# A change to a kernel

A Trainium2 kernel in raw Bass. Each change is traced through the code before it is run; then its result is given, and at the end why.

## The inputs

The reference program's inputs, by name, type and shape:

~~~text
L0_attn_a_hidden_states: float32 [2, 1024, 256]
L0_attn_a_Wq: float32 [256, 256]
L0_attn_a_bq: float32 [256]
L0_attn_a_Wk: float32 [256, 256]
L0_attn_a_bk: float32 [256]
L0_attn_a_Wv: float32 [256, 256]
L0_attn_a_bv: float32 [256]
L0_attn_a_Wo: float32 [256, 256]
L0_attn_a_bo: float32 [256]
L0_attn_b_wq: float32 [256, 256]
L0_attn_b_wk: float32 [256, 64]
L0_attn_b_wv: float32 [256, 64]
L0_attn_b_wo: float32 [256, 256]
L0_ffn_w_gate: float32 [256, 1024]
L0_ffn_w_up: float32 [256, 1024]
L0_ffn_w_down: float32 [1024, 256]
~~~

## The kernel

This version passes the check below. Parts that the changes do not touch are left out, as marked.

~~~python
from contextlib import ExitStack
import concourse.bass as bass
from concourse import mybir
F32 = mybir.dt.float32
BF16 = mybir.dt.bfloat16
F32R = mybir.dt.float32r
ALU = mybir.AluOpType
ACT = mybir.ActivationFunctionType
AX = mybir.AxisListType
P = 128
BATCH, SEQ, D = 2, 1024, 256
TOKENS = BATCH * SEQ
TILES = TOKENS // P
BT = SEQ // P
DK = D // P
HEADS, HD = 32, 8
KV_HEADS = 8
WINDOW = 128
MASK = -10000000000.0
SCALE = 1.0 / float(HD) ** 0.5
EPS = 1e-5
INNER = 1024
BANK = 512
HALF = SEQ // BANK
GH = 4
GPB = HEADS // GH
GROUPS = BATCH * GPB
PARTS = 3
BLOCKS = 6
RUNS = ((0, 3), (3, 2), (5, 1))
ROWS = HD * BLOCKS
PAR = 64
UNITS = HALF * BT
CHUNKS = GH * BT
CPH = CHUNKS // HALF
LAG = 2
TILE_AT = 10
SHIFT = 3
TURN = 5
LEAD = CHUNKS - 2 * SHIFT
PRING = 4
CH = TOKENS // BANK
CT = BANK // P
BAND_AT = 7 * P
AREA = 23552
TWO_ONES = (1.0019378662109375, -1.0058441162109375)
VW = 32
def masked_blocks(unit):
    qh, kt = divmod(unit, BT)
    return [(kind, kt + kind - qh * (BANK // P)) for kind in (0, 1)
            if kt + kind < BT and (kt + kind) // (BANK // P) == qh]
def chunk_of(c):
    qh, r = divmod(c, CPH)
    head, qt = divmod(r, BT // HALF)
    return qh, head, qt
EVENTS = GH * UNITS + 2 * HALF
POOL_BANKS = (6, 0, 1, 7)
def freed_by(a, g):
    return EVENTS * (GROUPS * a + g)
def exp_event(a, g, u, head, ahead=True):
    start = isinstance(g, int) and g == 0 and u < LAG
    return freed_by(a, g) + GH * u + head + start + (u >= LAG) + (u >= BT + LAG) + (u >= TURN) + (
        u >= BT + TURN and ahead)
def turn_event(a, g, qh):
    if qh:
        return freed_by(a, g) + GH * TURN + 1
    if isinstance(g, int) and g == 0:
        return freed_by(a, 0)
    return freed_by(a, g) - EVENTS + GH * (BT + TURN) + 3
def ctx_event(a, g, qh):
    if qh == 0:
        return freed_by(a, g) + GH * (BT + LAG) + 2
    if isinstance(g, int) and g == GROUPS - 1:
        return freed_by(a, GROUPS) - 1
    return freed_by(a, g) + EVENTS + GH * LAG
def share_banks():
    taken = [("ctx", 0, 0), ("turn", 0, 0)]
    freed = {("turn", 0, 0): turn_event(0, 0, 0)}
    for g in range(GROUPS):
# ... lines 80 to 90 left out
        for qh in range(HALF):
            freed["ctx", g, qh] = ctx_event(0, g, qh)
            if g or qh:
                freed["turn", g, qh] = turn_event(0, g, qh)
    order = sorted(freed, key=freed.get)
# ... lines 96 to 106 left out
BANK_OF, NEEDS = share_banks()
MASKED_UNITS = [u for u in range(UNITS) if masked_blocks(u)]
MPG = len(MASKED_UNITS)
def hybrid_kernel(nc, x_in, wq_a, bq_a, wk_a, bk_a, wv_a, bv_a, wo_a, bo_a,
                  wq_b, wk_b, wv_b, wo_b, w_gate, w_up, w_down, out):
    ctx = ExitStack()
    with ctx:
        def sb(name, shape, dt=F32):
            return ctx.enter_context(nc.sbuf_tensor(name, shape, dt))
        def sem(name):
            return ctx.enter_context(nc.semaphore(name))
        def dram(name, shape, dt):
            return nc.dram_tensor(name, shape, dt, kind="Internal").ap()
        q_stacks = dram("q_stacks", (GROUPS, GH, HD, BLOCKS, SEQ), BF16)
        k_stacks = dram("k_stacks", (GROUPS, GH, HD, BLOCKS, SEQ), BF16)
        k_stacks_b = dram("k_stacks_b", (GROUPS, HD, BLOCKS, SEQ), BF16)
        q_stacks_b = dram("q_stacks_b", (GROUPS, GH, HD, BLOCKS, SEQ), BF16)
        max_rows = dram("max_rows", (2, HALF, 2, PARTS, GH // 2 * BANK), BF16)
        ctx_rows = [dram(f"ctx_rows{a}", (GROUPS, GH, VW, SEQ), F32) for a in range(2)]
        inv_rows = [dram(f"inv_rows{a}", (BATCH, HEADS, SEQ), F32) for a in range(2)]
        x = sb("x", [P, TILES, D])
        xn = sb("xn", [P, BT, D])
        band_out = xn[:].rearrange("p (s t) d -> p s (t d)", s=2)
        xnT_at = nc.sbuf_base
# ... lines 131 to 150 left out
        vsb_b = sb("vsb_b", [P, GROUPS, BT, HD])
        mneg = sb("mneg", [P, HALF, CPH])
        mres1 = sb("mres1", [P, HALF, CPH])
        mres2 = sb("mres2", [P, HALF, CPH])
        nought = sb("nought", [P, HALF, CPH])
        mparts = sb("mparts", [P, HALF, 2, PARTS, CPH // 2], BF16)
        k_max_b = sb("k_max_b", [P, 2, BANK], BF16)
        mT = sb("mT", [CPH * PARTS, HALF, P], BF16)
        sums_at = nc.sbuf_base
        sums = sb("sums", [P, BATCH, 2 * P])
        isums = sb("isums", [P, BATCH, 2 * P])
        area_at = nc.sbuf_base
        area = sb("area", [P, AREA])
        def carve(at, shape, dt):
            n = 1
            for size in shape:
                n *= size
            end = at + n * (4 if dt == F32 else 2) // 4
            assert end <= AREA, end
            v = area[:, at:end]
            if dt != F32:
                v = v.bitcast(dt)
            names = "abcd"[:len(shape)]
            return v.rearrange("p (" + " ".join(names) + ") -> p " + " ".join(names),
                               **dict(zip(names, shape))), end
        probs, at = carve(0, [PRING, GH, BANK], F32)
        ctx_sb, at = carve(at, [HALF, BANK], F32)
        k_max, at = carve(at, [2, GH, BANK], BF16)
        k_st_at = at
        k_st, at = carve(at, [2, GH // 2, SEQ], BF16)
        vaug_at = at
        vaug, at = carve(at, [2, BT, GH, VW], F32)
        q_st_at = at
        q_st, at = carve(at, [2, GH // 2, SEQ], BF16)
        at = q_st_at + GH * SEQ
        q_max_at = at
        q_max, at = carve(at, [2, GH, SEQ], BF16)
        q_max_end = at
        hid, at = carve(0, [2, INNER // P, BANK], F32)
        gated, at = carve(at, [2, BANK], F32)
        mag, at = carve(at, [4, BANK], F32)
        wins, at = carve(at, [6, BANK], BF16)
        tally, at = carve(at, [4, BANK], BF16)
        tally2, at = carve(at, [4, BANK], BF16)
        assert at <= q_st_at
        parts_low, at = carve(0, [4, PARTS, SEQ], BF16)
        resid_low, at = carve(at, [2, BANK], F32)
        assert at <= k_st_at
        parts_mid, at = carve(PRING * GH * BANK, [2, PARTS, SEQ], BF16)
        assert at <= k_st_at
        parts_top, at = carve(q_st_at + GH * SEQ // 2, [1, PARTS, SEQ], BF16)
        parts_high, at = carve(q_st_at, [2, PARTS, SEQ], BF16)
        assert at <= q_max_at
        resid = [[resid_low[:, i] for i in range(2)],
                 [wqkvo[i][:].rearrange("p k n -> p (k n)") for i in range(2)]]
        ctxn, at = carve(q_max_at, [2, DK, BANK], F32)
        inv, at = carve(at, [2, DK, BANK], F32)
        assert at <= q_max_end
        xn_b, at = carve(q_max_at + GH * SEQ // 2, [BT, D], F32)
        assert at <= q_max_end
        parts_far, at = carve(q_max_at + GH * SEQ // 2, [1, PARTS, SEQ], BF16)
        parts = ([parts_low[:, i] for i in range(4)] + [parts_high[:, i] for i in range(2)]
                 + [parts_mid[:, i] for i in range(2)] + [parts_top[:, 0], parts_far[:, 0]])
        def over(name, at, shape):
            return nc.alloc_sbuf_tensor_at(name, shape, F32R, offset=at)
        wg_hi = over("wg_hi", vsb_at, [P, DK, INNER // P, P])
        wg_lo = over("wg_lo", vsb_at + 4 * DK * INNER, [P, DK, INNER // P, P])
        CHUNK_BYTES = 4 * DK * BANK
# ... lines 219 to 226 left out
        def xn_of(k, c):
            return xn_b if k == 2 and c >= 2 else xn
        psum = ctx.enter_context(nc.psum_tensor("psum", [P, 8, BANK], F32))
# ... lines 230 to 232 left out
        wf_loaded = sem("wf_loaded")
        bias_loaded = sem("bias_loaded")
        lead_stored = sem("lead_stored")
        stacks_stored = [sem(f"stacks_stored{i}") for i in range(10)]
        max_loaded = [sem(f"max_stack_loaded{i}") for i in range(2)]
        st_loaded = [sem(f"stack_loaded{i}") for i in range(2)]
        mrow_stored = sem("mrow_stored")
        mrow_loaded = sem("mrow_loaded")
        ctx_stored = sem("ctx_stored")
        sums_loaded = sem("sums_loaded")
        inv_stored = sem("inv_stored")
        ctx_loaded = [sem(f"ctx_loaded{i}") for i in range(2)]
        out_stored = sem("out_stored")
        const_ready = sem("const_ready")
        const_step, ones_set, vaug_set = sem("const_step"), sem("ones_set"), sem("vaug_set")
# ... lines 248 to 256 left out
        mT_ready, bank_freed = sem("mT_ready"), sem("bank_freed")
        st_ready, masked, pv_done = (sem(s) for s in ("st_ready", "masked", "pv_done"))
        isums_ready, ctxn_ready, o_ready = sem("isums_ready"), sem("ctxn_ready"), sem("o_ready")
        mask_started, max_started = sem("mask_started"), sem("max_started")
# ... lines 261 to 264 left out
        QUARTERS = [
# ... lines 266 to 268 left out
        PCH = [2 * len(q) for q in QUARTERS]
        PBASE = [0, BATCH * PCH[0]]
        VCH = [BT // 2, 1]
        VBASE = [0, BATCH * VCH[0]]
        def v_bank(a, b, v):
            if a:
                return 7 if b else 4
            return 4 + v if b == 0 and v < V_EARLY else 6 + v % 2
        ORDER = [[(0, 0), (1, 0), (0, 1), (1, 1), (2, 0), (3, 0), (2, 1), (3, 1)],
                 [(0, 0), (1, 0), (2, 0), (0, 1), (1, 1), (2, 1)]]
        def proj_bank(a, b, i):
            if a == 1 and b == 0:
                return 6 + i % 2
            if a == 1:
                return (0, 1, 2, 0, 1, 0)[i]
            return i % 2 if b else i % 4
        def turned_banks(k, c):
            if k == 2 and c == 3:
                return (0, 1)
            if k % 2 and c == 3:
                return (4, 5)
            return (2, 3) if (k == 2 and c == 2) or (k % 2 and c == 0) else (6, 7)
        O_BANKS = [(2, 3), (4, 5), (6, 7), (6, 7)]
        SD = 16 * len(RUNS)
        NQ = [len(q) for q in QUARTERS]
        QBASE = [0, BATCH * NQ[0]]
        w_a = [[wqkvo[0], wqkvo[1], wqkvo[2], wqkvo[3]], [wqo_b[0], wkv_b[0], wkv_b[1], wqo_b[1]]]
        STACK_DMAS = 64
        V_EARLY = 2
        V_CHUNKS = [(1, 5, CPH + 1, CPH + 3, CPH + 5, CPH + 7), (CPH + 3, CPH + 5, CPH + 7, CPH + 8)]
        V_TILES = BT // len(V_CHUNKS[1])
        P_CHUNKS = [range(0, CPH, 2), range(CPH + 2, CPH + 8, 2)]
        P_FIRST = [0, HALF + 1]
        def in_feed(a, g, c):
            return a == 1 and isinstance(g, int) and g == 0 and c < CPH
        def max_bank(a, g, c):
            return 6 if in_feed(a, g, c) else 2 + 2 * (c % 2)
        def turn_bank(a, g, qh):
            return 6 if in_feed(a, g, CPH * qh) else BANK_OF["turn", g, qh]
        SLOT = [0, 1, 2, 3, 0, 1, 2, 3] + [4, 5, 9, 6, 7, 8]
        def stored(slot, pairs):
            return SD * SLOT[:pairs].count(slot)
        def loads(G, buf):
            return STACK_DMAS // 2 * (G - buf) + STACK_DMAS
        block = ctx.enter_context(nc.Block())
        @block.sync
        def _(sp):
            def load_x(c):
                b, half = divmod(c, HALF)
                sp.dma_start(x[:, c * CT:(c + 1) * CT, :],
                             x_in[b, half * BANK:(half + 1) * BANK].rearrange("(t p) d -> p t d", p=P)
                             ).then_inc(x_loaded[c], 16)
# ... lines 321 to 333 left out
            def load_weights_b():
                for w, src in zip((*wqo_b, *wkv_b), (wq_b, wo_b, wk_b, wv_b)):
                    sp.dma_start(w[:], src.rearrange("(k p) n -> p k n", p=P)).then_inc(w_loaded[1], 16)
            def load_dense_weights():
                for w, src in zip(w_raw, (w_gate, w_up)):
                    sp.dma_start(w, src.rearrange("(k p) n -> p k n", p=P)).then_inc(wf_loaded, 16)
                sp.dma_start(wd[:].rearrange("p (h r) n -> p h r n", h=2),
                             w_down.rearrange("(h p r) n -> p h r n", h=2, r=4)).then_inc(wf_loaded, 16)
# ... lines 342 to 358 left out
            def split_whole(a, b, j):
                sp.wait_ge(lo_done, PBASE[a] + b * PCH[a] + ORDER[a].index((j, 1)) + 1)
# ... lines 361 to 378 left out
            def store_first_stacks():
                for j in range(2):
                    split_whole(0, 0, j)
                    store_rows(0, 0, j, 0, GH * HD, lead_stored)
                sp.wait_ge(lead_stored, 2 * SD)
                load_max_stack(0, 0, 0)
                for j in range(2):
                    store_rows(0, 0, j, GH * HD, P, stacks_stored[SLOT[j]])
            def load_max_rows(a, g, buf):
                for row_half in range(2):
                    lo = PAR * row_half
                    qs = (q_stacks, q_stacks_b)[a]
                    sp.dma_start(q_max[lo:lo + ROWS, buf, :, :],
                                 qs[g].rearrange("a d k t -> (d k) a t")).then_inc(max_loaded[buf], 16)
                    keys = slice(row_half * BANK, (row_half + 1) * BANK)
                    if a == 0:
                        sp.dma_start(k_max[lo:lo + ROWS, buf, :, :],
                                     k_stacks[g, :, :, :, keys].rearrange(
                                         "a d k t -> (d k) a t")).then_inc(max_loaded[buf], 16)
                    else:
                        sp.dma_start(k_max_b[lo:lo + ROWS, buf, :],
                                     k_stacks_b[g, :, :, keys].rearrange("d k t -> (d k) t")
                                     ).then_inc(max_loaded[buf], 16)
            def load_st_rows(a, g, buf):
                for par in range(2):
                    lo = PAR * par
                    qs = (q_stacks, q_stacks_b)[a]
                    sp.dma_start(q_st[lo:lo + ROWS, buf, :, :],
                                 qs[g, par::2].rearrange("a d k t -> (d k) a t")).then_inc(st_loaded[buf], 16)
                    if a == 0:
                        sp.dma_start(k_st[lo:lo + ROWS, buf, :, :],
                                     k_stacks[g, par::2].rearrange("a d k t -> (d k) a t")).then_inc(st_loaded[buf], 16)
                    else:
                        sp.dma_start(k_st[lo:lo + ROWS, buf, 0, :],
                                     k_stacks_b[g].rearrange("d k t -> (d k) t")).then_inc(st_loaded[buf], 16)
            def load_max_stack(a, g, buf):
                if not isinstance(g, int) or g >= 2 or a:
                    sp.wait_ge(max_ready, CHUNKS * (GROUPS * a + g - 1))
                load_max_rows(a, g, buf)
            def load_st_stack(a, g, buf):
                if not isinstance(g, int) or g >= 2 or a:
                    sp.wait_ge(st_ready, GH * UNITS * (GROUPS * a + g - 1))
                load_st_rows(a, g, buf)
            def move_max(a, g, buf, qh):
                n = HALF * (GROUPS * a + g) + qh
                sp.wait_ge(bank_freed, turn_event(a, g, qh) + 1)
                if not isinstance(g, int) or n >= 4:
                    sp.wait_ge(mrow_loaded, 32 * (n - 3))
                sp.dma_start(max_rows[buf, qh].rearrange("a c (i t) -> (a c i) t", t=P),
                             mT[:, qh, :]).then_inc(mrow_stored, 16)
                sp.wait_ge(mrow_stored, 16 * (n + 1))
                for par in range(2):
                    lo = PAR * par + ROWS
                    sp.dma_start(q_st[lo:lo + PARTS, buf, :, qh * BANK:(qh + 1) * BANK],
                                 max_rows[buf, qh, par].rearrange("c (i t) -> c i t", i=GH // 2)
                                 ).then_inc(mrow_loaded, 16)
            def store_ctx(a, g, qh):
                sp.wait_ge(bank_freed, ctx_event(a, g, qh) + 1)
                sp.dma_start(ctx_rows[a][g, :, :, qh * BANK:(qh + 1) * BANK], ctx_sb[:, qh, :]).then_inc(ctx_stored, 16)
            def group(a, g, buf, first=False, ahead=2):
                if ahead >= 1:
                    load_st_stack(a, g + 1, 1 - buf)
                else:
                    store_inverses(a, 0)
                if not first:
                    store_ctx(a, g - 1, 1)
                move_max(a, g, buf, 1)
                if ahead == 2:
                    load_max_stack(a, g + 2, buf)
                elif ahead == 1:
                    sp.wait_ge(max_ready, CHUNKS * (GROUPS * a + g + 1))
                    for c in range(HALF):
                        load_ctx(a, c)
                else:
                    sp.wait_ge(max_ready, CHUNKS * GROUPS * (a + 1))
                    sp.wait_ge(inv_stored, 16 * (BATCH * a + 1))
                    for c in range(HALF):
                        load_inv(a, c)
                store_ctx(a, g, 0)
                if ahead >= 1:
                    move_max(a, g + 1, 1 - buf, 0)
            def stored_all(a, batches):
                n = QBASE[a] + batches * NQ[a]
                for i in sorted(set(SLOT[QBASE[a]:n])):
                    sp.wait_ge(stacks_stored[i], stored(i, n))
            def load_sums(a, b):
                sp.dma_start(sums[:, b, :],
                             ctx_rows[a][b * GPB:(b + 1) * GPB, :, HD, :].rearrange(
                                 "g i (s c) -> g i s c", c=2 * P)).then_inc(sums_loaded, 16)
            def store_inverses(a, b):
                sp.wait_ge(isums_ready, BATCH * a + b + 1)
                sp.dma_start(inv_rows[a][b].rearrange("h (s c) -> h s c", c=2 * P),
                             isums[:, b, :]).then_inc(inv_stored, 16)
            def load_ctx(a, c):
                b, qh = divmod(c, HALF)
                for m in range(DK):
                    g0 = b * GPB + m * (GPB // DK)
                    sp.dma_start(ctxn[:, c % 2, m, :],
                                 ctx_rows[a][g0:g0 + GPB // DK, :, 0:HD, qh * BANK:(qh + 1) * BANK]
                                 ).then_inc(ctx_loaded[c % 2], 16)
            def load_inv(a, c):
                b, qh = divmod(c, HALF)
                hs = HEADS // DK
                for m in range(DK):
                    sp.dma_start(inv[:, c % 2, m, :],
                                 inv_rows[a][b, m * hs:(m + 1) * hs, qh * BANK:(qh + 1) * BANK].rearrange(
                                     "h (o t) -> h o t", o=1).to_broadcast((hs, HD, BANK))
                                 ).then_inc(ctx_loaded[c % 2], 16)
            for a in range(2):
# ... lines 488 to 505 left out
                if a == 0:
                    load_weights_b()
                stored_all(a, BATCH)
                with sp.Fori(0, GPB // 2) as i:
                    group(a, 2 * i + 1, 1)
                    group(a, 2 * i + 2, 0)
                sp.wait_ge(ctx_stored, 16 * (HALF * (GROUPS * a + GPB) + 1))
                load_sums(a, 0)
                group(a, GPB + 1, 1)
                group(a, GPB + 2, 0)
                if a == 0:
                    load_dense_weights()
                with sp.Fori(GPB // 2 + 1, (GROUPS - 4) // 2) as i:
                    group(a, 2 * i + 1, 1)
                    group(a, 2 * i + 2, 0)
                group(a, GROUPS - 3, 1)
                group(a, GROUPS - 2, 0, ahead=1)
                group(a, GROUPS - 1, 1, ahead=0)
                store_ctx(a, GROUPS - 1, 1)
                sp.wait_ge(ctx_stored, 16 * HALF * GROUPS * (a + 1))
                load_sums(a, 1)
                store_inverses(a, 1)
                sp.wait_ge(inv_stored, 16 * BATCH * (a + 1))
                for c in (HALF, HALF + 1):
                    sp.wait_ge(o_ready, 8 * a + 2 * (c - 1))
                    load_ctx(a, c)
# ... lines 532 to 539 left out
        def _(pe):
# ... lines 541 to 559 left out
            def project_half(a, b, i):
# ... lines 561 to 572 left out
                for k in range(DK):
                    mm = pe.matmul(psum[0:rows, proj_bank(a, b, i), :], w_a[a][w][:, k, m * P:m * P + rows],
                                   xnT[:, HALF * b + half, k, :],
                                   start=(k == 0), stop=(k == DK - 1))
                mm.then_inc(proj_ready, 1)
            def project_v(a, b, v, tiles=None):
# ... lines 579 to 587 left out
                if n >= 2:
                    pe.wait_ge(v_done, n - 1)
                for t in tiles or range(per):
                    c, tok = divmod(b * SEQ + (v * per + t) * P, BANK)
                    for k in range(DK):
                        mm = pe.matmul(psum[:, v_bank(a, b, v), t * width:(t + 1) * width], xnT[:, c, k, tok:tok + P],
                                       w_a[a][2][:, k, :], start=(k == 0), stop=(k == DK - 1))
                if not tiles or tiles[-1] == per - 1:
                    mm.then_inc(v_ready, 1)
            def max_scores(a, g, buf, c):
                qh, head, qt = chunk_of(c)
                tile, n = qh * (BT // HALF) + qt, CHUNKS * (GROUPS * a + g) + c
                if c == 0:
                    pe.wait_ge(max_loaded[buf], loads(GROUPS * a + g, buf))
                    if in_feed(a, g, c):
                        pe.wait_ge(rest_done, PBASE[1] + PCH[1])
                if not isinstance(g, int) or n >= 2:
                    pe.wait_ge(max_used, n if in_feed(a, g, c) else n - 1)
                for half in (1, 0):
                    lo = PAR * half
                    mm = pe.matmul(psum[:, max_bank(a, g, c) + half, :],
                                   q_max[lo:lo + ROWS, buf, head, tile * P:(tile + 1) * P],
                                   k_max_b[lo:lo + ROWS, buf, :] if a else k_max[lo:lo + ROWS, buf, head, :],
                                   start=True, stop=True)
                mm.then_inc(max_ready, 1)
            def take_bank(a, *user):
                if NEEDS[user] is not None:
                    pe.wait_ge(bank_freed, freed_by(a, 0) + NEEDS[user] + 1)
                elif a:
                    pe.wait_ge(bank_freed, freed_by(a, 0))
            def turn_max(a, g, qh):
                n = HALF * (GROUPS * a + g) + qh
                pe.wait_ge(mparts_ready, n + 1)
                take_bank(a, "turn", g, qh)
                bank = psum[:, turn_bank(a, g, qh), :].bitcast(BF16)
                pe.transpose(bank[0:CPH * PARTS, 0:P], mparts[:, qh].rearrange("p a c i -> p (a c i)"),
                             ident_bf[:]).then_inc(mT_ready, 1)
            def scores(a, g, buf, u, head, ahead):
                qh, kt = divmod(u, BT)
                if head == 0 and u == 0:
                    pe.wait_ge(st_loaded[buf], loads(GROUPS * a + g, buf))
                if head == 0 and kt == 0:
                    pe.wait_ge(mrow_loaded, 32 * (HALF * (GROUPS * a + g) + qh + 1))
                take_bank(a, "exp", g, u, head)
                lo = PAR * (head % 2)
                pe.matmul(psum[:, BANK_OF["exp", g, u, head], :],
                          k_st[lo:lo + ROWS + PARTS, buf, 0 if a else head // 2, kt * P:(kt + 1) * P],
                          q_st[lo:lo + ROWS + PARTS, buf, head // 2, qh * BANK:(qh + 1) * BANK],
                          start=True, stop=True).then_inc(st_ready, 1)
            def times_v(a, g, buf, u, part, ahead):
                qh, kt = divmod(u, BT)
                if part == 0:
                    if a == 1 and u in MASKED_UNITS:
                        pe.wait_ge(masked, MPG * g + MASKED_UNITS.index(u) + 1)
                    else:
                        pe.wait_ge(bank_freed, exp_event(a, g, u, GH - 1, ahead) + 1)
                    if u == 0:
                        pe.wait_ge(vaug_ready, GROUPS * a + g + 1)
                    if kt == 0:
                        take_bank(a, "ctx", g, qh)
                cols = slice(part * BANK // 2, (part + 1) * BANK // 2)
                for head in range(GH):
                    mm = pe.matmul(psum[head * VW:(head + 1) * VW, BANK_OF["ctx", g, qh], cols], vaug[:, buf, kt, head, :],
                                   probs[:, u % PRING, head, cols], start=(kt == 0 and part == 0),
                                   stop=(kt == BT - 1), skip_group_check=True)
                if part == 1:
                    mm.then_inc(pv_done, 1)
            def group(a, g, buf, first=False, ahead=True):
                for u in range(UNITS):
                    if u == TURN:
                        turn_max(a, g, 1)
                    if u == BT + TURN and ahead:
                        turn_max(a, g + 1, 0)
                    if not ahead and TILE_AT <= u < TILE_AT + CT:
                        project_tile(a, u - TILE_AT)
                    v = (u - LAG) % UNITS
                    of = (a, g, buf, v) if u >= LAG else (a, g - 1, 1 - buf, v)
                    for step in range(2):
                        scores(a, g, buf, u, 2 * step, ahead)
                        c = LEAD + 2 * u + step
                        if c < CHUNKS:
                            max_scores(a, g, buf, c)
                        elif ahead:
                            max_scores(a, g + 1, 1 - buf, c - CHUNKS)
                        if u < LAG and first:
                            scores(a, g, buf, u, 2 * step + 1, ahead)
                        else:
                            scores(a, g, buf, u, 2 * step + 1, ahead)
                            times_v(*of, step, ahead or u < LAG)
# ... lines 677 to 689 left out
            def project_out(a, c):
                for t in range(4):
                    project_tile(a, 4 * c + t)
            def gate_up(f, c, h, leading=(), rows=range(4)):
                pe.wait_ge(ln_evac, 2 * (4 * (2 * f + 1) + c) + 2)
                if f == 0 and c == 0 and h == 0:
                    pe.wait_ge(whole_split, 2 * DK)
                pair = ((wg_hi, wg_lo, 0, gate_ready), (wu_hi, wu_lo, 2, up_ready))
                def times_high(w_hi, w_lo, to, r):
                    for part in (w_hi, w_lo):
                        for k in range(DK):
                            pe.matmul(to, part[:, k, 4 * h + r, :], xd_hi[c][:, k, :],
                                      start=(part is w_hi and k == 0), stop=False)
                def times_low(w_hi, to, r, done):
                    for k in range(DK):
                        mm = pe.matmul(to, w_hi[:, k, 4 * h + r, :], xd_lo[c][:, k, :], start=False,
                                       stop=(k == DK - 1))
                    mm.then_inc(done, 1)
# ... lines 708 to 839 left out
        def _(act):
            def norm(k, c):
                n, lo = 4 * k + c, c % 2 * CT
                act.wait_ge(ln_mv, n + 1)
                if n == 0:
                    act.wait_ge(const_ready, 1)
                act.activation(std[:, lo:lo + CT], mv[:, lo:lo + CT, 1], ACT.Sqrt, bias=eps[:]).then_inc(ln_sd, 1)
            def copy_transposed(k, c):
                n = 4 * k + c
                if k == 1 and c == 0:
                    act.wait_ge(whole_split, 2 * DK)
                for tp in range(2):
                    act.wait_ge(ln_tr, 2 * n + tp + 1)
                    to = xd_hi[c] if k % 2 else xnT[:, c]
                    act.copy(to[:, :, 2 * tp * P:(2 * tp + 2) * P].rearrange("p d (t c) -> p d t c", t=2),
                        psum[:, turned_banks(k, c)[tp], :].rearrange("p (t d c) -> p d t c", t=2, d=DK)
                    ).then_inc(ln_evac, 1)
            def high(a, b, i):
# ... lines 858 to 872 left out
                if a == 0:
                    act.activation(dst, psum[0:rows, proj_bank(a, b, i), :], ACT.Identity,
                                   bias=bqk[:, w, m:m + 1]).then_inc(hi_done, 1)
                else:
                    act.copy(dst, psum[0:rows, proj_bank(a, b, i), :]).then_inc(hi_done, 1)
            def middle(a, b, i):
                j, half = ORDER[a][i]
                w, m, rows = QUARTERS[a][j]
                n, s = PBASE[a] + b * PCH[a] + i, QBASE[a] + b * NQ[a] + j
                act.wait_ge(rest_done, n + 1)
                act.copy(parts[SLOT[s]][0:rows, 1, half * BANK:(half + 1) * BANK],
                         resid[a][n % 2][0:rows, :]).then_inc(mid_done, 1)
            def split_step(a, b, i):
                if i < PCH[a]:
                    high(a, b, i)
                if i:
                    middle(a, b, i - 1)
            def exps(a, g, u, ahead, like):
                G = GROUPS * a + g
                if not isinstance(g, int) or UNITS * G + u >= PRING:
                    act.wait_ge(pv_done, UNITS * G + u - PRING + 1)
                for head in range(GH):
                    act.wait_ge(st_ready, GH * (UNITS * G + u) + head + 1)
                    act.activation(probs[:, u % PRING, head, :],
                                   psum[:, BANK_OF["exp", like, u, head], :], ACT.Exp,
                                   scale=SCALE).then_inc(bank_freed, 1)
            def copy_turned(a, g, qh, like):
                n = HALF * (GROUPS * a + g) + qh
                act.wait_ge(mT_ready, n + 1)
                if not isinstance(g, int) or n >= 2:
                    act.wait_ge(mrow_stored, 16 * (n - 1))
                bank = psum[:, turn_bank(a, like, qh), :].bitcast(BF16)
                act.copy(mT[:, qh, :], bank[0:CPH * PARTS, 0:P]).then_inc(bank_freed, 1)
            def copy_ctx(a, g, qh, like):
                n = HALF * (GROUPS * a + g) + qh
                act.wait_ge(pv_done, UNITS * (GROUPS * a + g) + (qh + 1) * BT)
                if not isinstance(g, int) or n >= 2:
                    act.wait_ge(ctx_stored, 16 * (n - 1))
                act.copy(ctx_sb[:, qh, :], psum[:, BANK_OF["ctx", like, qh], :]).then_inc(bank_freed, 1)
            def group(a, g, like, first=False, ahead=True):
                for u in range(UNITS):
                    if u == LAG and not first:
                        copy_ctx(a, g - 1, 1, like - 1)
                    if u == BT + LAG:
                        copy_ctx(a, g, 0, like)
                    if u == TURN:
                        copy_turned(a, g, 1, like)
                    if u == BT + TURN and ahead:
                        copy_turned(a, g + 1, 0, like + 1)
                    if first and a == 0 and 1 <= u <= 2:
                        stacks_out(0, (u + 1,))
                    if first and a == 1 and u == BT:
                        stacks_out(1, range(3))
                    exps(a, g, u, ahead, like)
            def silu_and_size(f, c, h, turned=None):
                if c == 0 and h == 0:
                    act.wait_ge(ctx_stored, 16 * HALF * GROUPS * (f + 1))
                for r in range(5):
                    n = 32 * f + 8 * c + 4 * h + r
                    if r < 4:
                        act.wait_ge(gate_ready, n + 1)
                        if n >= 2:
                            act.wait_ge(hid_done, n - 1)
                        act.activation(gated[:, r % 2, :], psum[:, r % 2, :], ACT.Silu).then_inc(silu_done, 1)
                    if r == 4 and turned:
                        copy_transposed(*turned)
                    if r:
                        act.wait_ge(hid_done, n)
                        if r == 1 and 8 * f + 2 * c + h:
                            act.wait_ge(wins_done, 3 * (8 * f + 2 * c + h))
                        act.activation(mag[:, r - 1, :], hid[:, c % 2, 4 * h + r - 1, :],
                                       ACT.Abs).then_inc(mag_done, 1)
            def stacks_out(a, quarters):
                n = QBASE[a] + BATCH * NQ[a]
                for i in sorted(SLOT[n - NQ[a] + j] for j in quarters):
                    act.wait_ge(stacks_stored[i], stored(i, n))
            def attend(a):
                if a == 0:
                    copy_turned(a, 0, 0, 0)
                    stacks_out(0, range(2))
                group(a, 0, 0, first=True)
                with act.Fori(0, (GROUPS - 2) // 2) as i:
                    group(a, 2 * i + 1, 1)
                    group(a, 2 * i + 2, 2)
                group(a, GROUPS - 1, GROUPS - 1, ahead=False)
                norm(2 * a + 1, 0)
                copy_ctx(a, GROUPS - 1, 1, GROUPS - 1)
# ... lines 960 to 1016 left out
        def _(dve):
# ... lines 1018 to 1034 left out
            def scale(k, c):
                n, lo = 4 * k + c, c % 2 * CT
                dve.wait_ge(ln_sd, n + 1)
                if k == 2 and c == 2:
                    dve.wait_ge(stacks_stored[9], SD)
                dve.reciprocal(rstd[:, lo:lo + CT], std[:, lo:lo + CT]).then_inc(ln_rstd, 1)
                dve.wait_ge(ln_rstd, n + 1)
                for t in range(CT):
                    if n >= 2 and t % 2 == 0:
                        dve.wait_ge(ln_tr, 2 * (n - 2) + t // 2 + 1)
                    dve.tensor_scalar(xn_of(k, c)[:, lo + t, :], x[:, c * CT + t, :], mv[:, lo + t, 0:1],
                                      rstd[:, lo + t:lo + t + 1], ALU.subtract, ALU.mult).then_inc(ln_xn, 1)
            def norm(k, c):
                measure(k, c)
                scale(k, c)
            def residue(k, c):
                for tp in range(2):
                    dve.wait_ge(ln_evac, 2 * (4 * k + c) + tp + 1)
                    cols = slice(2 * tp * P, (2 * tp + 2) * P)
                    dve.tensor_tensor(xd_lo[c][:, :, cols].rearrange("p d (t c) -> p d t c", t=2),
                                      psum[:, turned_banks(k, c)[tp], :].rearrange("p (t d c) -> p d t c", t=2, d=DK),
                                      xd_hi[c][:, :, cols].bitcast(F32).rearrange("p d (t c) -> p d t c", t=2),
                                      ALU.subtract).then_inc(xd_split, 1)
            def split_dense_weights():
                dve.wait_ge(wf_loaded, 48)
                dve.wait_ge(vaug_ready, GROUPS)
                pairs = [(w_raw[i][:, k, :].rearrange("p (h c r) -> p h r c", h=2, r=4),
                          hi[:, k].rearrange("p (h r) c -> p h r c", h=2),
                          lo[:, k].rearrange("p (h r) c -> p h r c", h=2))
                         for i, (hi, lo) in enumerate(((wg_hi, wg_lo), (wu_hi, wu_lo))) for k in range(DK)]
                for whole, hi, lo in pairs:
                    dve.tensor_copy(hi, whole).then_inc(whole_hi, 1)
                for n, (whole, hi, lo) in enumerate(pairs):
                    dve.wait_ge(whole_hi, n + 1)
                    dve.tensor_tensor(lo, whole, hi.bitcast(F32), ALU.subtract).then_inc(whole_split, 1)
            def copy_v(a, b, v):
# ... lines 1071 to 1078 left out
                else:
                    dve.tensor_copy(
                        vsb_b[:, b * GPB:(b + 1) * GPB, :, :].rearrange("p g k c -> p k g c"),
                        bank.rearrange("p (k g c) -> p k g c", k=BT, g=GPB)).then_inc(v_done, 1)
            def rest(a, b, i):
                j, half = ORDER[a][i]
# ... lines 1085 to 1097 left out
            def low(a, b, i):
                j, half = ORDER[a][i]
                w, m, rows = QUARTERS[a][j]
                n, s = PBASE[a] + b * PCH[a] + i, QBASE[a] + b * NQ[a] + j
                dve.wait_ge(mid_done, n + 1)
                dve.tensor_tensor(parts[SLOT[s]][0:rows, 2, half * BANK:(half + 1) * BANK],
                                  resid[a][n % 2][0:rows, :],
                                  parts[SLOT[s]][0:rows, 1, half * BANK:(half + 1) * BANK],
                                  ALU.subtract).then_inc(lo_done, 1)
            def split_step(a, b, i):
                if i < PCH[a]:
                    rest(a, b, i)
                if i and b == 0:
                    low(a, b, i - 1)
            def maxima(a, g, c):
                qh, head, qt = chunk_of(c)
                r = c % CPH
                G = GROUPS * a + g
# ... lines 1116 to 1130 left out
            def group(a, g):
                for c in range(CHUNKS):
                    maxima(a, g + 1, c)
            def invert_sums(a, b):
                dve.wait_ge(sums_loaded, 16 * (BATCH * a + b + 1))
                dve.reciprocal(isums[:, b, :], sums[:, b, :]).then_inc(isums_ready, 1)
            def divide_ctx(a, c):
                dve.wait_ge(ctx_loaded[c % 2], 64 * (2 * a + c // 2 + 1))
                dve.tensor_tensor(ctxn[:, c % 2], ctxn[:, c % 2], inv[:, c % 2], ALU.mult).then_inc(ctxn_ready, 1)
            def add_attention(a, c):
                for pair in range(2):
                    n = 2 * c + pair
                    dve.wait_ge(o_ready, 8 * a + n + 1)
                    xs = x[:, 2 * n:2 * n + 2, :].rearrange("p t d -> p (t d)")
                    dve.tensor_tensor(xs, psum[:, O_BANKS[c][pair], :], xs, ALU.add).then_inc(x_attended, 1)
            def gated_product(f, c, h, r):
                n = 4 * (8 * f + 2 * c + h) + r
                if c >= 2 and h == 0 and r == 0:
                    dve.wait_ge(down_ready, 8 * f + 2 * (c - 1))
                dve.wait_ge(up_ready, n + 1)
                dve.wait_ge(silu_done, n + 1)
                dve.tensor_tensor(hid[:, c % 2, 4 * h + r, :], psum[:, 2 + r % 2, :], gated[:, r % 2, :],
                                  ALU.mult).then_inc(hid_done, 1)
# ... lines 1154 to 1207 left out
            def add_down(f, c, leading=()):
                for pair in range(2):
                    if leading:
                        maxima(1, 0, leading[2 * pair])
                    dve.wait_ge(down_ready, 8 * f + 2 * c + pair + 1)
                    xs = x[:, 4 * c + 2 * pair:4 * c + 2 * pair + 2, :]
                    dve.tensor_tensor(xs, psum[:, 4 + pair, :].rearrange("p (t d) -> p t d", t=2), xs,
                                      ALU.add).then_inc(x_fed, 1)
                    if leading[2 * pair + 1:]:
                        maxima(1, 0, leading[2 * pair + 1])
# ... lines 1218 to 1303 left out
        def _(pool):
# ... lines 1305 to 1312 left out
            def extend_v(a, g, buf):
                G = GROUPS * a + g
                if not isinstance(g, int) or g >= 2:
                    pool.wait_ge(pv_done, UNITS * (G - 1))
                if isinstance(g, int) and g < 2:
                    pool.wait_ge(v_done, VBASE[a] + (g + 1) * VCH[a])
# ... lines 1319 to 1325 left out
            def low(a, b, i):
                j, half = ORDER[a][i]
                w, m, rows = QUARTERS[a][j]
                n, s = PBASE[a] + b * PCH[a] + i, QBASE[a] + b * NQ[a] + j
                pool.wait_ge(mid_done, n + 1)
                pool.tensor_tensor(parts[SLOT[s]][0:rows, 2, half * BANK:(half + 1) * BANK],
                                  resid[a][n % 2][0:rows, :],
                                  parts[SLOT[s]][0:rows, 1, half * BANK:(half + 1) * BANK],
                                  ALU.subtract).then_inc(lo_done, 1)
            def split_max(a, g, qh):
                G = GROUPS * a + g
                n = HALF * G + qh
                pool.wait_ge(max_used, CHUNKS * G + CPH * (qh + 1))
                if not isinstance(g, int) or n >= 2:
                    pool.wait_ge(mT_ready, n - 1)
                def view(t):
                    return t[:, qh, :].rearrange("p (a i) -> p a i", a=2)
# ... lines 1343 to 1354 left out
            def mask_probs(a, g, u, ahead):
                pool.wait_ge(bank_freed, exp_event(a, g, u, GH - 1, ahead) + 1)
                pool.sem_inc(mask_started, 1)
                for kind, tile in masked_blocks(u):
                    v = probs[:, u % PRING, :, tile * P:(tile + 1) * P]
                    if kind == 0:
                        ins = pool.affine_select(out=v, in_=v, compare_op=ALU.is_ge, fill=0.0, base=0,
                                                 pattern=[[0, GH], [-1, P]], channel_multiplier=1)
                    else:
                        ins = pool.affine_select(out=v, in_=v, compare_op=ALU.is_gt, fill=0.0, base=0,
                                                 pattern=[[0, GH], [1, P]], channel_multiplier=-1)
                ins.then_inc(masked, 1)
            def group(a, g, buf, ahead=True):
                for u in range(UNITS):
                    if u == SHIFT:
                        split_max(a, g, 1)
                    if u == BT + SHIFT and ahead:
                        split_max(a, g + 1, 0)
                    if a == 1 and u in MASKED_UNITS:
                        mask_probs(a, g, u, ahead)
                    if u == 6 and ahead:
                        extend_v(a, g + 1, 1 - buf)
            def make_band():
                pool.memset(band[:], MASK).then_inc(const_step, 1)
                pool.wait_ge(const_step, 2)
                pool.affine_select(out=band[:], in_=band[:], compare_op=ALU.is_ge, fill=0.0, base=WINDOW - BAND_AT,
                                   pattern=[[1, 15 * P]], channel_multiplier=-1).then_inc(const_step, 1)
                pool.wait_ge(const_step, 3)
                pool.affine_select(out=band[:], in_=band[:], compare_op=ALU.is_gt, fill=0.0, base=BAND_AT,
                                   pattern=[[-1, 15 * P]], channel_multiplier=1).then_inc(const_step, 1)
# ... lines 1385 to 1412 left out
_INS = ["L0_attn_a_hidden_states", "L0_attn_a_Wq", "L0_attn_a_bq", "L0_attn_a_Wk", "L0_attn_a_bk", "L0_attn_a_Wv",
        "L0_attn_a_bv", "L0_attn_a_Wo", "L0_attn_a_bo", "L0_attn_b_wq", "L0_attn_b_wk", "L0_attn_b_wv",
        "L0_attn_b_wo", "L0_ffn_w_gate", "L0_ffn_w_up", "L0_ffn_w_down"]
_OUTS = [((2, 1024, 256), "float32")]
def kernel(**inputs):
# ... lines 1418 to 1423 left out
    for name in _INS:
        a = _np.ascontiguousarray(inputs[name])
        arrays[f"in_{name}_dram"] = a
        args.append(nc.dram_tensor(f"in_{name}_dram", a.shape, _mybir.dt.from_np(a.dtype), kind="ExternalInput").ap())
    for i, (shape, dtype) in enumerate(_OUTS):
        dt = _mybir.dt.from_np(_np.dtype(dtype))
        args.append(nc.dram_tensor(f"out_{i}_dram", shape, dt, kind="ExternalOutput").ap())
# ... lines 1431 to 1434 left out
~~~

## The check

Each version is built for the chip and then run in the instruction-level simulator with its race detector on. The run must end, and the outputs must be finite and agree with the reference within bounds. A version can fail by a data race, a semaphore race, a deadlock, NaN or inf, wrong values, a read of memory that it has not written, or a refusal by the build. The simulator fills memory that was never written with NaN and refuses most reads of bytes that still belong to an earlier tile.

## Change 1, to the kernel above

~~~diff
--- before.py
+++ after.py
@@ -35,8 +35,8 @@
 CPH = CHUNKS // HALF
 LAG = 2
 TILE_AT = 10
-SHIFT = 3
-TURN = 5
+SHIFT = 4
+TURN = 6
 LEAD = CHUNKS - 2 * SHIFT
 PRING = 4
 CH = TOKENS // BANK
@@ -121,7 +121,6 @@
         k_stacks = dram("k_stacks", (GROUPS, GH, HD, BLOCKS, SEQ), BF16)
         k_stacks_b = dram("k_stacks_b", (GROUPS, HD, BLOCKS, SEQ), BF16)
         q_stacks_b = dram("q_stacks_b", (GROUPS, GH, HD, BLOCKS, SEQ), BF16)
-        max_rows = dram("max_rows", (2, HALF, 2, PARTS, GH // 2 * BANK), BF16)
         ctx_rows = [dram(f"ctx_rows{a}", (GROUPS, GH, VW, SEQ), F32) for a in range(2)]
         inv_rows = [dram(f"inv_rows{a}", (BATCH, HEADS, SEQ), F32) for a in range(2)]
         x = sb("x", [P, TILES, D])
@@ -181,7 +180,7 @@
         vaug_at = at
         vaug, at = carve(at, [2, BT, GH, VW], F32)
         q_st_at = at
-        q_st, at = carve(at, [2, GH // 2, SEQ], BF16)
+        q_st, at = carve(at, [2, HALF, GH // 2, BANK], BF16)
         at = q_st_at + GH * SEQ
         q_max_at = at
         q_max, at = carve(at, [2, GH, SEQ], BF16)
@@ -236,9 +235,8 @@
         stacks_stored = [sem(f"stacks_stored{i}") for i in range(10)]
         max_loaded = [sem(f"max_stack_loaded{i}") for i in range(2)]
         st_loaded = [sem(f"stack_loaded{i}") for i in range(2)]
-        mrow_stored = sem("mrow_stored")
         mrow_loaded = sem("mrow_loaded")
-        ctx_stored = sem("ctx_stored")
+        ctx_stored = [sem(f"ctx_stored{i}") for i in range(HALF)]
         sums_loaded = sem("sums_loaded")
         inv_stored = sem("inv_stored")
         ctx_loaded = [sem(f"ctx_loaded{i}") for i in range(2)]
@@ -293,9 +291,9 @@
         NQ = [len(q) for q in QUARTERS]
         QBASE = [0, BATCH * NQ[0]]
         w_a = [[wqkvo[0], wqkvo[1], wqkvo[2], wqkvo[3]], [wqo_b[0], wkv_b[0], wkv_b[1], wqo_b[1]]]
-        STACK_DMAS = 64
+        MAX_DMAS, ST_DMAS = 64, 96
         V_EARLY = 2
-        V_CHUNKS = [(1, 5, CPH + 1, CPH + 3, CPH + 5, CPH + 7), (CPH + 3, CPH + 5, CPH + 7, CPH + 8)]
+        V_CHUNKS = [(1, 5, CPH + 1, CPH + 3, CPH + 5, CPH + 7), (CPH + 2, CPH + 4, CPH + 6, CPH + 7)]
         V_TILES = BT // len(V_CHUNKS[1])
         P_CHUNKS = [range(0, CPH, 2), range(CPH + 2, CPH + 8, 2)]
         P_FIRST = [0, HALF + 1]
@@ -308,8 +306,8 @@
         SLOT = [0, 1, 2, 3, 0, 1, 2, 3] + [4, 5, 9, 6, 7, 8]
         def stored(slot, pairs):
             return SD * SLOT[:pairs].count(slot)
-        def loads(G, buf):
-            return STACK_DMAS // 2 * (G - buf) + STACK_DMAS
+        def loads(G, buf, each):
+            return each // 2 * (G - buf) + each
         block = ctx.enter_context(nc.Block())
         @block.sync
         def _(sp):
@@ -403,8 +401,11 @@
                 for par in range(2):
                     lo = PAR * par
                     qs = (q_stacks, q_stacks_b)[a]
-                    sp.dma_start(q_st[lo:lo + ROWS, buf, :, :],
-                                 qs[g, par::2].rearrange("a d k t -> (d k) a t")).then_inc(st_loaded[buf], 16)
+                    for qh in range(HALF):
+                        tokens = slice(qh * BANK, (qh + 1) * BANK)
+                        sp.dma_start(q_st[lo:lo + ROWS, buf, qh, :, :],
+                                     qs[g, par::2, :, :, tokens].rearrange("a d k t -> (d k) a t")
+                                     ).then_inc(st_loaded[buf], 16)
                     if a == 0:
                         sp.dma_start(k_st[lo:lo + ROWS, buf, :, :],
                                      k_stacks[g, par::2].rearrange("a d k t -> (d k) a t")).then_inc(st_loaded[buf], 16)
@@ -422,19 +423,15 @@
             def move_max(a, g, buf, qh):
                 n = HALF * (GROUPS * a + g) + qh
                 sp.wait_ge(bank_freed, turn_event(a, g, qh) + 1)
-                if not isinstance(g, int) or n >= 4:
-                    sp.wait_ge(mrow_loaded, 32 * (n - 3))
-                sp.dma_start(max_rows[buf, qh].rearrange("a c (i t) -> (a c i) t", t=P),
-                             mT[:, qh, :]).then_inc(mrow_stored, 16)
-                sp.wait_ge(mrow_stored, 16 * (n + 1))
+                if not isinstance(g, int) or n:
+                    sp.wait_ge(mrow_loaded, 32 * n)
                 for par in range(2):
-                    lo = PAR * par + ROWS
-                    sp.dma_start(q_st[lo:lo + PARTS, buf, :, qh * BANK:(qh + 1) * BANK],
-                                 max_rows[buf, qh, par].rearrange("c (i t) -> c i t", i=GH // 2)
-                                 ).then_inc(mrow_loaded, 16)
+                    lo, rows = PAR * par + ROWS, PARTS * CPH // 2
+                    sp.dma_start(q_st[lo:lo + PARTS, buf, qh, :, :],
+                                 mT[rows * par:rows * (par + 1), qh, :]).then_inc(mrow_loaded, 16)
             def store_ctx(a, g, qh):
                 sp.wait_ge(bank_freed, ctx_event(a, g, qh) + 1)
-                sp.dma_start(ctx_rows[a][g, :, :, qh * BANK:(qh + 1) * BANK], ctx_sb[:, qh, :]).then_inc(ctx_stored, 16)
+                sp.dma_start(ctx_rows[a][g, :, :, qh * BANK:(qh + 1) * BANK], ctx_sb[:, qh, :]).then_inc(ctx_stored[qh], 16)
             def group(a, g, buf, first=False, ahead=2):
                 if ahead >= 1:
                     load_st_stack(a, g + 1, 1 - buf)
@@ -509,7 +506,8 @@
                 with sp.Fori(0, GPB // 2) as i:
                     group(a, 2 * i + 1, 1)
                     group(a, 2 * i + 2, 0)
-                sp.wait_ge(ctx_stored, 16 * (HALF * (GROUPS * a + GPB) + 1))
+                sp.wait_ge(ctx_stored[0], 16 * (GROUPS * a + GPB + 1))
+                sp.wait_ge(ctx_stored[1], 16 * (GROUPS * a + GPB))
                 load_sums(a, 0)
                 group(a, GPB + 1, 1)
                 group(a, GPB + 2, 0)
@@ -522,7 +520,8 @@
                 group(a, GROUPS - 2, 0, ahead=1)
                 group(a, GROUPS - 1, 1, ahead=0)
                 store_ctx(a, GROUPS - 1, 1)
-                sp.wait_ge(ctx_stored, 16 * HALF * GROUPS * (a + 1))
+                for qh in range(HALF):
+                    sp.wait_ge(ctx_stored[qh], 16 * GROUPS * (a + 1))
                 load_sums(a, 1)
                 store_inverses(a, 1)
                 sp.wait_ge(inv_stored, 16 * BATCH * (a + 1))
@@ -598,7 +597,7 @@
                 qh, head, qt = chunk_of(c)
                 tile, n = qh * (BT // HALF) + qt, CHUNKS * (GROUPS * a + g) + c
                 if c == 0:
-                    pe.wait_ge(max_loaded[buf], loads(GROUPS * a + g, buf))
+                    pe.wait_ge(max_loaded[buf], loads(GROUPS * a + g, buf, MAX_DMAS))
                     if in_feed(a, g, c):
                         pe.wait_ge(rest_done, PBASE[1] + PCH[1])
                 if not isinstance(g, int) or n >= 2:
@@ -625,14 +624,14 @@
             def scores(a, g, buf, u, head, ahead):
                 qh, kt = divmod(u, BT)
                 if head == 0 and u == 0:
-                    pe.wait_ge(st_loaded[buf], loads(GROUPS * a + g, buf))
+                    pe.wait_ge(st_loaded[buf], loads(GROUPS * a + g, buf, ST_DMAS))
                 if head == 0 and kt == 0:
                     pe.wait_ge(mrow_loaded, 32 * (HALF * (GROUPS * a + g) + qh + 1))
                 take_bank(a, "exp", g, u, head)
                 lo = PAR * (head % 2)
                 pe.matmul(psum[:, BANK_OF["exp", g, u, head], :],
                           k_st[lo:lo + ROWS + PARTS, buf, 0 if a else head // 2, kt * P:(kt + 1) * P],
-                          q_st[lo:lo + ROWS + PARTS, buf, head // 2, qh * BANK:(qh + 1) * BANK],
+                          q_st[lo:lo + ROWS + PARTS, buf, qh, head // 2, :],
                           start=True, stop=True).then_inc(st_ready, 1)
             def times_v(a, g, buf, u, part, ahead):
                 qh, kt = divmod(u, BT)
@@ -900,14 +899,14 @@
                 n = HALF * (GROUPS * a + g) + qh
                 act.wait_ge(mT_ready, n + 1)
                 if not isinstance(g, int) or n >= 2:
-                    act.wait_ge(mrow_stored, 16 * (n - 1))
+                    act.wait_ge(mrow_loaded, 32 * (n - 1))
                 bank = psum[:, turn_bank(a, like, qh), :].bitcast(BF16)
                 act.copy(mT[:, qh, :], bank[0:CPH * PARTS, 0:P]).then_inc(bank_freed, 1)
             def copy_ctx(a, g, qh, like):
-                n = HALF * (GROUPS * a + g) + qh
-                act.wait_ge(pv_done, UNITS * (GROUPS * a + g) + (qh + 1) * BT)
-                if not isinstance(g, int) or n >= 2:
-                    act.wait_ge(ctx_stored, 16 * (n - 1))
+                G = GROUPS * a + g
+                act.wait_ge(pv_done, UNITS * G + (qh + 1) * BT)
+                if not isinstance(g, int) or G:
+                    act.wait_ge(ctx_stored[qh], 16 * G)
                 act.copy(ctx_sb[:, qh, :], psum[:, BANK_OF["ctx", like, qh], :]).then_inc(bank_freed, 1)
             def group(a, g, like, first=False, ahead=True):
                 for u in range(UNITS):
@@ -926,7 +925,8 @@
                     exps(a, g, u, ahead, like)
             def silu_and_size(f, c, h, turned=None):
                 if c == 0 and h == 0:
-                    act.wait_ge(ctx_stored, 16 * HALF * GROUPS * (f + 1))
+                    for qh in range(HALF):
+                        act.wait_ge(ctx_stored[qh], 16 * GROUPS * (f + 1))
                 for r in range(5):
                     n = 32 * f + 8 * c + 4 * h + r
                     if r < 4:
~~~

### Trace

1. The diff, in order.
 - SHIFT 3→4 and TURN 5→6, so LEAD goes 26→24.
 - DRAM `max_rows` is removed.
 - `q_st` is carved as [2, HALF, GH//2, BANK].
 - `mrow_stored` is removed, and `ctx_stored` becomes two semaphores.
 - STACK_DMAS becomes 64 for max and 96 for st. V_CHUNKS[1] becomes (18, 20, 22, 23). `loads` takes `each`.
 - The q_st load is split by qh. `move_max` copies mT straight to q_st. `store_ctx` increments `ctx_stored[qh]`.
 - The `ctx_stored` waits in sp and act are rewritten, and `copy_turned` waits on `mrow_loaded`.
 - `scores` indexes the new q_st.

2. Constants: CHUNKS=32, CPH=16, UNITS=16, EVENTS=4·16+4=68. Do the event formulas still match ACT's order?
 - Middle group: ctx(g-1,1) is copied before the exps of u=2. The turn comes before u=6, with 24 exps and one ctx ahead of it, so index 25. `GH * TURN + 1` gives 25.
 - For g=0 there is no ctx copy, but the start turn counts one, again 25.
 - ctx qh=0 at u=10: 40+2=42, matching `GH * (BT + LAG) + 2`.
 - Next turn at u=14: 56+3=59, matching `turn_event` with qh=0.
 The terms that depend on the turn are expressed through TURN, and 6 stays between 2 and 10. The last group drops the u=14 turn, and `and ahead` covers that.

3. Does the maxima pipeline still reach each turn?
 - PE issues chunk 24+2u+step. Chunk 31 falls at u=3 step 1. Pool splits half 1 at u=4, and PE turns at u=6.
 - Chunk 15 of the next group falls at u=11 step 1. Pool splits at u=12, and PE turns at u=14.
 - Masked units are 0–3 and 11–15. Pool runs split_max before mask 12. PE needs mask 12 in times_v at u=14, and the split needs only PE work from u=11.
 - PE's u=8 scores need the row moved after ACT's u=6 copy.
 No cycle forms.

4. SP order inside a group: the st load of g+1 waits for scores through g-1, then come ctx (g-1,1), the turn at u=6, the max load waiting on chunk 31 (u=3), ctx (g,0) at u=10 and the turn at u=14. Apart from the max load, whose u=3 condition is already met by the turn at u=6, these are monotone. For group GROUPS-2 the wait `CHUNKS * (GROUPS * a + g + 1)` is met at u=3, before ctxn overwrites q_max buffer 0. Closed.

5. Load counts. `load_st_rows` issues 2 par × (2 q + 1 k)=6 DMAs, 96. `loads(2, 0, 96)` = 48·2+96 = 192, and `loads(1, 1, 96)` = 96. For a=1 G=16, buf 0: 768+96=864=9·96. Max loads remain 4 DMAs, 64. PE's two calls pass the right constant.

6. q_st layout. Total bf16 elements per partition stay 2·2·512·2=4096, so later offsets hold (`at` is reset anyway). The load writes [48,2,512] from `(d k) a t`. Strides d=6·SEQ and k=SEQ still merge with t sliced. The matmul reads `[.., buf, qh, head // 2, :]`, 512 wide. That is the same head and tokens as before.

7. Direct move. mT rows are (a c i) with a=2, c=3, i=8: 48 rows. `rows = PARTS * CPH // 2` = 24, so par 0 takes rows 0–23 and par 1 rows 24–47. Each source is [24,128]. The destination is q_st[48:51] or [112:115], [3,2,512], both 3072 elements. Source row 8c+i lands at partition c, element 128i. With i=4·(head//2)+qt that is head-pair then token, what the old path through `max_rows` gave.

8. Is the shape mismatch legal? `load_ctx` already pairs [128,512] with [4,4,8,512], so ranks may differ, though there the last dims agree. Here the last dims are 128 and 512. The Trainium skill warns that an SBUF side whose later dim steps partitions mis-addresses. As written, the source steps partitions only in dim 0 and the destination has partitions in dim 0 and contiguous elements after. Neither pattern breaks that rule. Whether the builder reshapes either side is not in the printed lines, so some risk of refusal or misplacement remains.

9. Semaphore of the move. Move n waits `mrow_loaded >= 32 * n`, so at most one pair is in flight. The Trainium skill says an intermediate value with two DMAs on one semaphore proves nothing for the earlier. Here the pair is always waited in full: PE at 32(n+1), SP at 32n. ACT's wait 32(n-1) before rewriting mT[:, qh] means moves 0..n-2 landed, since move n-1 starts only after that value. n=2: 32; n=32 (a=1): 992. Closed by the 32·n line.

10. Write-after-read on q_st rows 48–50: the reader two groups back is covered by `st_ready` ≥ 64·(G-1) in load_st_stack, which SP passes before either move to that buffer. The initial calls are left out.

11. `ctx_stored`. Before copying (G,qh), ACT waits 16·G, meaning stores 0..G-1 of that half. Store G follows that copy, so each semaphore has one store in flight. The batch-0 sums wait comes after groups 1..8: half 0 has stored groups 0..8 (9=GPB+1), half 1 groups 0..7 (8). Both match. The end waits 16·16·(a+1), also matching.

12. The shorter lead. Chunk 24 would no longer be reached, and V_CHUNKS[1] now ends at 23. V_TILES stays 2 and the tuple has four entries. V_CHUNKS[0] also ends at 23, and P_CHUNKS ends at 22. Does an early score overwrite bank 7 while DVE copies v? The last v chunk uses bank 7 in both passes. PE's chunk 24 waits for 23 maxima and chunk 25 for 24 maxima. Previously chunk 26 guaranteed 25 maxima, so the cushion shrinks. If head 1 took bank 7 with no other wait, copy_v at chunk 23 could be unordered. Bank assignment (share_banks), copy_v's place and any v_done wait in the opening are left out, so this stays open as a risk, not shown as a fault.

13. The same question for projection banks 0 and 1: i=4 at chunk 20 and i=5 (bank 0) at 22. The deciding placement is again left out. V and P chunks now coincide at 18, 20 and 22. They use banks 7 versus 0/1, so no bank conflict follows from the coincidence.

14. Weighing. Counts, events, layout and buffer reuse all agree in the printed lines. The riskiest new access is the SBUF-to-SBUF copy of mT into q_st, ordered by `sp.wait_ge(mrow_loaded, 32 * n)` and ACT's 32·(n-1). The residual risks are a race on bank 7 at the opening and a refusal of the differing shapes. A pass is forecast.

Verdict before the run: it passes the check (chance of passing: 68 in 100).

### Result

The version passed the check.

## Why change 1 passed

A near version failed with a semaphore race:

~~~text
SemaphoreRace: Activation (I-15318) waits for semaphore $125 ctx_stored >= 16, which can be met by SP (I-149) (incremented it to 16) and also by SP (I-209) (incremented it to 32): on hardware the wait may pass after either.
~~~

From that version to this one (the hunks that bear on the fault; 3 others are left out):

~~~diff
--- before.py
+++ after.py
@@ -237,5 +237,5 @@
         st_loaded = [sem(f"stack_loaded{i}") for i in range(2)]
         mrow_loaded = sem("mrow_loaded")
-        ctx_stored = sem("ctx_stored")
+        ctx_stored = [sem(f"ctx_stored{i}") for i in range(HALF)]
         sums_loaded = sem("sums_loaded")
         inv_stored = sem("inv_stored")
@@ -432,5 +432,5 @@
             def store_ctx(a, g, qh):
                 sp.wait_ge(bank_freed, ctx_event(a, g, qh) + 1)
-                sp.dma_start(ctx_rows[a][g, :, :, qh * BANK:(qh + 1) * BANK], ctx_sb[:, qh, :]).then_inc(ctx_stored, 16)
+                sp.dma_start(ctx_rows[a][g, :, :, qh * BANK:(qh + 1) * BANK], ctx_sb[:, qh, :]).then_inc(ctx_stored[qh], 16)
             def group(a, g, buf, first=False, ahead=2):
                 if ahead >= 1:
@@ -902,8 +904,8 @@
                 act.copy(mT[:, qh, :], bank[0:CPH * PARTS, 0:P]).then_inc(bank_freed, 1)
             def copy_ctx(a, g, qh, like):
-                n = HALF * (GROUPS * a + g) + qh
-                act.wait_ge(pv_done, UNITS * (GROUPS * a + g) + (qh + 1) * BT)
-                if not isinstance(g, int) or n >= 2:
-                    act.wait_ge(ctx_stored, 16 * (n - 1))
+                G = GROUPS * a + g
+                act.wait_ge(pv_done, UNITS * G + (qh + 1) * BT)
+                if not isinstance(g, int) or G:
+                    act.wait_ge(ctx_stored[qh], 16 * G)
                 act.copy(ctx_sb[:, qh, :], psum[:, BANK_OF["ctx", like, qh], :]).then_inc(bank_freed, 1)
             def group(a, g, like, first=False, ahead=True):
~~~

The easiest place to break was the `ctx_stored` wait, because the old mrow round trip is gone. On one counter, `copy_ctx` for n=2 waits for 16, meaning store (0,0). SP goes on to store (0,1), whose increment leads to 32, with nothing in between that waits for the first store. The message says exactly this: `>= 16` can be met by I-149 or by I-209.

The passing version increments `ctx_stored[qh]` and waits `act.wait_ge(ctx_stored[qh], 16 * G)`. Store (G,qh) needs the `bank_freed` event of copy (G,qh), which follows that wait, so each semaphore has one store in flight.

In the kernel before the change, one counter also passed. What protected it was likely `sp.wait_ge(mrow_stored, 16 * (n + 1))`, which falls between the two stores. The Trainium skill's DMA page says a semaphore increment is strongly ordered after earlier writes of that SDMA engine, and the mT store (48 rows on both sides) divides over all 16 engines, so its full count follows the earlier ctx store on whichever engines that store used. The new `move_max` waits only for the previous move, before issuing its own DMA.

The deciding rule is in the message. The same page says that two DMAs in flight on one semaphore can meet a wait before the first has landed, so `ctx_sb` could be overwritten under its store. No chip run was made.

The trace in hindsight. The forecast was right. Step 11 decided the point that the near version isolates: store G follows the copy that waits `16·G`, "so each semaphore has one store in flight"; its 9 and 8 stores at the batch-0 sums recount correctly. Step 9 does the same for `mrow_loaded`. The trace did not say why the single counter had been safe before, namely the removed `mrow_stored` wait.

Step 8 rested on unseen builder behaviour for [24,128] against [3,2,512], and the pass settles that for the build and the simulator. Steps 12 and 13 rested on left-out `share_banks`, `copy_v` and opening lines; the pass shows no race there under the check.

To carry over. When a change removes a DMA completion wait from a queue, check every other counter that the queue's DMAs share: each wait needs every increment that it does not count to be ordered after the wait itself or after the increments that it counts, which a semaphore per buffer can give.
